# A change to a kernel

A Trainium2 kernel in Tile for eight cores. Each change is traced through the code before it is run; then its result is given, and at the end why.

## The inputs

From the reference program:

~~~python
kernel_name = 'mk_xattn_ffn_d1_seqx_r4_635667'
~~~

The reference program's inputs, by name, type and shape, before any split over the cores:

~~~text
x: bfloat16 [2, 1024, 256]
ctx_1024: bfloat16 [2, 64, 256]
L0_xattn_Wq: bfloat16 [256, 256]
L0_xattn_bq: bfloat16 [256]
L0_xattn_Wk: bfloat16 [256, 256]
L0_xattn_bk: bfloat16 [256]
L0_xattn_Wv: bfloat16 [256, 256]
L0_xattn_bv: bfloat16 [256]
L0_ffn_Wq: bfloat16 [256, 512]
L0_ffn_Wkv: bfloat16 [256, 1024]
L0_ffn_Ws: bfloat16 [256, 8]
L0_ffn_Wo: bfloat16 [8, 64, 256]
L0_ffn_bo: bfloat16 [8, 256]
~~~

## The kernel

This version passes the check below.

~~~python
import numpy as np
import concourse.bass as bass
from concourse import mybir
from concourse.libnrt import PhysicalAddress
from concourse.masks import make_identity
from concourse.replica_groups import (
    get_dma_mask_from_physical,
    logical_to_physical_core_id,
)
AF = mybir.ActivationFunctionType
ALU = mybir.AluOpType
AX = mybir.AxisListType
BF = mybir.dt.bfloat16
F32 = mybir.dt.float32
POOL = mybir.EngineType.Pool
SP = mybir.EngineType.SP
ENGINES = [mybir.EngineType.PE, mybir.EngineType.Activation, mybir.EngineType.DVE, POOL, SP]
EPS = 1e-5
LOW, HIGH = 1e-25, 1e30
SUMS = 8 * 256
CHIP = [list(range(8))]
PAIRS = 4
VC = 260
def input_shard_spec():
    return {
        "x": ("core_a", ("core_b", "hbm"), None),
        "ctx_1024": ("core_a", None, None),
    }
def _place(arm):
    rank = arm.logical % 8
    base = arm.logical - rank
    return rank, [logical_to_physical_core_id(base + q, arm.node_id_4) for q in range(8)]
class _InOrder:
    def __init__(self, tc, engine):
        self._tc, self._engine = tc, engine
    def __getattr__(self, name):
        call = getattr(self._engine, name)
        return lambda *a, **k: self._tc.keep_in_program_order(call(*a, **k))
def kernel(tc, ins, outs):
    nc = tc.nc
    pe, act, dve, pool = (_InOrder(tc, e) for e in (nc.tensor, nc.scalar, nc.vector, nc.gpsimd))
    out = outs[0]
    with (
        tc.sbuf_pool(name="const", bufs=1) as cp,
        tc.sbuf_pool(name="pt", bufs=6) as ptp,
        tc.psum_pool(name="ps", bufs=1) as pp,
    ):
        def sb(shape, name, dt=BF):
            return cp.tile(shape, dt, name=name)
        ctx = sb([64, 256], "ctx")
        x_sb = sb([128, 2, 256], "x_sb")
        wq = sb([128, 2, 256], "wq")
        wk = sb([128, 2, 256], "wk")
        wv = sb([128, 2, 256], "wv")
        bq = sb([128, 2], "bq")
        bv = sb([128, 256], "bv")
        wqf = sb([128, 2, 512], "wqf")
        wkvf = sb([128, 2, 1024], "wkvf")
        ws = sb([128, 2, 8], "ws")
        wo = sb([128, 4, 256], "wo")
        bo = sb([128, 256], "bo")
        pool.memset(bv[:], 0.0)
        pool.memset(bo[:], 0.0)
        for dst, src in (
            (wk, ins["L0_xattn_Wk"][:, :].rearrange("(k p) c -> p k c", p=128)),
            (ctx, ins["ctx_1024"][0]),
            (x_sb, ins["x"][0].rearrange("(p j) c -> p j c", j=2)),
            (wq, ins["L0_xattn_Wq"][:, :].rearrange("(k p) c -> p k c", p=128)),
            (wv, ins["L0_xattn_Wv"][:, :].rearrange("(k p) c -> p k c", p=128)),
            (bq, ins["L0_xattn_bq"][:].rearrange("(k p) -> p k", p=128)),
            (bv[0:1], ins["L0_xattn_bv"][:].unsqueeze(0)),
            *((wkvf[:, k], ins["L0_ffn_Wkv"][k * 128:(k + 1) * 128, :]) for k in range(2)),
            *((wqf[:, k], ins["L0_ffn_Wq"][k * 128:(k + 1) * 128, :]) for k in range(2)),
            (ws, ins["L0_ffn_Ws"][:, :].rearrange("(k p) h -> p k h", p=128)),
            *((wo[:, g], ins["L0_ffn_Wo"][2 * g:2 * g + 2].rearrange("h d e -> (h d) e")) for g in range(4)),
            (bo[0:8], ins["L0_ffn_bo"][:, :]),
        ):
            nc.sync.dma_start(out=dst if isinstance(dst, bass.AP) else dst[:], in_=src)
        eps = sb([128, 1], "eps", F32)
        dve.memset(eps[:], EPS)
        warm = sb([128, 1], "warm")
        act.preload_act_table_set("natural_log_exp_and_others")
        act.activation(warm[:], eps[:], AF.Ln)
        ones = sb([128, 128], "ones")
        dve.memset(ones[:], 1.0)
        ident = sb([128, 128], "ident")
        make_identity(nc, ident[:])
        qT = [sb([128, PAIRS, 128], f"qT{j}") for j in range(2)]
        ko = [sb([128, PAIRS, 128], f"ko{j}") for j in range(2)]
        vo = [sb([128, 2 * VC], f"vo{j}") for j in range(2)]
        kr = [sb([128, 3, PAIRS * 128], f"kr{j}") for j in range(2)]
        vr = [sb([128, 3, 2 * VC], f"vr{j}") for j in range(2)]
        for j in range(2):
            pool.memset(vo[j][:].rearrange("p (b e) -> p b e", e=65)[:, :, 64:65], 1.0)
        every = [sb([128, 8, 256], f"every{j}") for j in range(2)]
        again = [sb([128, 8, 256], f"again{j}") for j in range(2)]
        n_own = sb([1, 16], "n_own", F32)
        n_all = sb([1, 8, 16], "n_all", F32)
        pool.memset(n_own[:], 0.0)
        identf = sb([128, 128], "identf", F32)
        pool.tensor_copy(identf[:], ident[:])
        def ps_s(shape, name, dt=F32):
            return pp.tile(shape, dt, name=name, tag="s", bufs=2)
        def ps_a(i, shape, name, dt=F32):
            return pp.tile(shape, dt, name=name, tag=f"a{i}")
        def ptr(out_ap, in_ap, n=128):
            pe.transpose(out_ap, in_ap, ident[:n, :n])
        def keep_warm(dump, n):
            for _ in range(n):
                pe.matmul(dump, ones[:], ones[:], start=True, stop=True, skip_group_check=True)
        kc_ps = ps_a(3, [128, 512], "kc_ps")
        keep_warm(kc_ps[:, 384:512], 18)
        wkT = sb([128, 2, 256], "wkT")
        wkT_ps = [ps_a(c, [128, 256], f"wkT_ps{c}", BF) for c in range(2)]
        for c in range(2):
            for k in range(2):
                ptr(wkT_ps[c][:, k * 128:(k + 1) * 128], wk[:, k, c * 128:(c + 1) * 128])
        ctxT_ps = ps_a(2, [128, 2, 64], "ctxT_ps", BF)
        for c in range(2):
            ptr(ctxT_ps[:, c], ctx[:, c * 128:(c + 1) * 128], 64)
        act.copy(wkT[:, 0], wkT_ps[0][:])
        dve.tensor_copy(wkT[:, 1], wkT_ps[1][:])
        ctxT = sb([128, 2, 64], "ctxT")
        dve.tensor_copy(ctxT[:], ctxT_ps[:])
        xT_ps = ps_s([128, 2, 256], "xT_ps", BF)
        xT = sb([128, 2, 256], "xT")
        def turn_x(j):
            cols = slice(j * 128, (j + 1) * 128)
            for c in range(2):
                ptr(xT_ps[:, c, cols], x_sb[:, j, c * 128:(c + 1) * 128])
        keep_warm(kc_ps[:, 384:512], 2)
        turn_x(0)
        wqs = sb([128, 2], "wqs", F32)
        wqsb = sb([128, 2, 2], "wqsb")
        junk = sb([128, 256], "junk")
        for k in range(2):
            act.activation(junk[:], wq[:, k], AF.Copy, scale=-1.0, accum_out=wqs[:, k:k + 1])
        pool.tensor_copy(wqsb[:, 0], wqs[:])
        pool.tensor_tensor(wqsb[:, 1], wqs[:], wqsb[:, 0], op=ALU.subtract)
        st = [sb([128, 6], f"st{i}", F32) for i in range(4)]
        mv = sb([128, 4, 2], "mv", F32)
        rst = [sb([128, n], f"rs{i}", F32) for i, n in enumerate((2, 1, 1))]
        rs = [rst[0][:, 0:1], rst[0][:, 1:2], rst[1][:], rst[2][:]]
        def inverse_std(t, i, n):
            act.activation(t, mv[:, i:i + n, 1], AF.Ln, bias=eps[:])
            act.activation(t, t, AF.Exp, scale=-0.5)
        for j in range(2):
            dve.bn_stats(st[j][:], x_sb[:, j])
        kcv = kc_ps[:, 0:128].rearrange("p (m s) -> p m s", m=2)
        for m in range(2):
            for k in range(2):
                pe.matmul(kcv[:, m], wkT[:, k, m * 128:(m + 1) * 128], ctxT[:, k], start=(k == 0), stop=(k == 1))
        kc = sb([128, 2, 2, 64], "kc")
        dve.tensor_copy(kc[:, 0], kcv)
        for j in range(2):
            dve.bn_aggr(mv[:, j], st[j][:])
        dve.tensor_tensor(kc[:, 1], kcv, kc[:, 0], op=ALU.subtract)
        turn_x(1)
        dve.tensor_copy(xT[:], xT_ps[:])
        inverse_std(rst[0][:], 0, 2)
        wvT_ps = ps_s([128, 2, 256], "wvT_ps", BF)
        for k in range(2):
            for c in range(2):
                ptr(wvT_ps[:, c, k * 128:(k + 1) * 128], wv[:, k, c * 128:(c + 1) * 128])
        wvT = sb([128, 2, 256], "wvT")
        m_ps = ps_a(0, [128, 2, 64], "m_ps")
        for half in range(2):
            for m in range(2):
                for k in range(2):
                    pe.matmul(m_ps[:, m], wq[:, k, m * 128:(m + 1) * 128], kc[:, half, k], start=(half + m + k == 0), stop=(half + k == 2), skip_group_check=True)
        bqk_ps = ps_a(1, [128, 2, 64], "bqk_ps")
        for half in range(2):
            for k in range(2):
                pe.matmul(bqk_ps[:, 0], bq[:, k:k + 1].to_broadcast([128, 128]), kc[:, half, k], start=(half + k == 0), stop=(half + k == 2), skip_group_check=True)
        for a, b in ((0, 0), (1, 0), (0, 1)):
            for k in range(2):
                pe.matmul(bqk_ps[:, 1], wqsb[:, a, k:k + 1].to_broadcast([128, 128]), kc[:, b, k], start=False, stop=(b + k == 2), skip_group_check=True)
        m_sb = sb([128, 2, 2, 64], "m_sb")
        dve.tensor_copy(m_sb[:, 0], m_ps[:])
        dve.tensor_tensor(m_sb[:, 1], m_ps[:], m_sb[:, 0], op=ALU.subtract)
        bqk = sb([128, 64], "bqk", F32)
        act.copy(wvT[:], wvT_ps[:])
        act.copy(bqk[:], bqk_ps[:, 0])
        nm = sb([128, 2], "nm", F32)
        t0 = sb([128, 2, 64], "t0", F32)
        pool.tensor_tensor(nm[:], mv[:, 0:2, 0], rst[0][:], op=ALU.mult)
        for j in range(2):
            dve.scalar_tensor_tensor(t0[:, j], bqk_ps[:, 1], nm[:, j:j + 1], bqk[:], op0=ALU.mult, op1=ALU.add)
        vc_ps = ps_a(2, [128, 512], "vc_ps")
        vc = sb([64, 2, 256], "vc")
        t1 = sb([128, 2, 64], "t1", F32)
        nmax = sb([128, 2], "nmax", F32)
        pc = sb([128, 2, 64], "pc")
        pcs = sb([128, 2], "pcs", F32)
        pcr = sb([128, 2], "pcr", F32)
        pcT = sb([64, 2, 128], "pcT")
        x1 = sb([128, 2, 256], "x1", F32)
        x1b = sb([128, 2, 2, 256], "x1b")
        h2 = sb([128, 2, 256], "h2")
        h2T = [sb([128, 2, 128], f"h2T{j}") for j in range(2)]
        mu2 = [mv[:, 2 + j, 0:1] for j in range(2)]
        sc_ps = [ps_a(3 - 3 * j, [128, 64], f"sc_ps{j}") for j in range(2)]
        pe.matmul(vc_ps[:64, 0:256], ones[:, 0:64], bv[:], start=True, stop=False)
        for k in range(2):
            pe.matmul(vc_ps[:64, 0:256], ctxT[:, k], wvT[:, k], start=False, stop=(k == 1))
        for j in range(2):
            for half in range(2):
                for k in range(2):
                    pe.matmul(sc_ps[j][:], xT[:, k, j * 128:(j + 1) * 128], m_sb[:, half, k], start=(half + k == 0), stop=(half + k == 2))
        act.copy(vc[:, 0], vc_ps[:64, 0:256])
        for j in range(2):
            dve.scalar_tensor_tensor(t1[:, j], sc_ps[j][:], rs[j], t0[:, j], op0=ALU.mult, op1=ALU.add)
            dve.tensor_reduce(nmax[:, j:j + 1], t1[:, j], axis=AX.X, op=ALU.max, negate=True)
            act.activation(pc[:, j], t1[:, j], AF.Exp, bias=nmax[:, j:j + 1], accum_out=pcs[:, j:j + 1])
        dve.tensor_tensor(vc[:, 1], vc_ps[:64, 0:256], vc[:, 0], op=ALU.subtract)
        dump = ps_a(1, [128, 512], "dump")
        keep_warm(dump[:, 384:512], 10)
        pcT_ps = [dump[0:64, 0:64].bitcast(BF), ps_s([64, 128], "pcT_ps1", BF)[:]]
        for j in range(2):
            ptr(pcT_ps[j], pc[:, j])
        dve.tensor_copy(pcT[:, 0], pcT_ps[0])
        act.copy(pcT[:, 1], pcT_ps[1])
        for j in range(2):
            dve.reciprocal(pcr[:, j:j + 1], pcs[:, j:j + 1])
        av_ps = [ps_a(2 + j, [128, 256], f"av_ps{j}") for j in range(2)]
        for j in range(2):
            for half in range(2):
                pe.matmul(av_ps[j][:], pcT[:, j], vc[:, half], start=(half == 0), stop=(half == 1))
        wsm_ps = dump[:, 128:136]
        for k in range(2):
            pe.matmul(wsm_ps, ones[:], ws[:, k], start=(k == 0), stop=(k == 1), skip_group_check=True)
        wsf = sb([128, 2, 8], "wsf", F32)
        k_ps = ps_s([128, 4, 128], "k_ps")
        x1T = sb([128, 2, 2, 128], "x1T", F32)
        x1T_ps = [ps_a(0, [128, 2, 128], "x1T_ps0"), ps_s([128, 2, 128], "x1T_ps1")]
        def residual(j):
            dve.scalar_tensor_tensor(x1[:, j], av_ps[j][:], pcr[:, j:j + 1], x_sb[:, j], op0=ALU.mult, op1=ALU.add)
        def moments(j):
            dve.bn_stats(st[2 + j][:], x1[:, j])
            dve.bn_aggr(mv[:, 2 + j], st[2 + j][:])
        def turn_x1(j):
            for c in range(2):
                pe.transpose(x1T_ps[j][:, c], x1[:, j, c * 128:(c + 1) * 128], identf[:])
        z = sb([128, 2, 8], "z", F32)
        ez = sb([128, 2, 8], "ez", F32)
        def logits(j, bank):
            z_ps = ps_a(bank, [128, 8], f"z_ps{j}")
            for k in range(2):
                pe.matmul(z_ps[:], x1T[:, j, k], wsf[:, k], start=(k == 0), stop=(k == 1))
            return z_ps
        def scale(j, z_ps):
            dve.tensor_scalar(z[:, j], z_ps[:], rs[2 + j], None, op0=ALU.mult)
        def turn_h2(j):
            h2T_ps = ps_s([128, 2, 128], f"h2T_ps{j}", BF) if j else ps_a(1, [128, 2, 128], f"h2T_ps{j}", BF)
            for c in range(2):
                ptr(h2T_ps[:, c], h2[:, j, c * 128:(c + 1) * 128])
            dve.tensor_copy(h2T[j][:], h2T_ps[:])
        def project(bank, w, out, j, half, copy):
            ps = bank if isinstance(bank, bass.AP) else ps_a(bank, [128, 2, 128], f"p_ps{bank}")[:]
            for i in range(2):
                for k in range(2):
                    p = 2 * half + i
                    pe.matmul(ps[:, i], w[:, k, p * 128:(p + 1) * 128], h2T[j][:, k], start=(i + k == 0), stop=(k == 1), skip_group_check=True)
            copy(out[j][:, 2 * half:2 * half + 2], ps)
        def project_v(j, g):
            ps = ps_a(1 + g, [128, 256], f"v_ps{j}{g}")
            for k in range(2):
                pe.matmul(ps[:], h2T[j][:, k], wkvf[:, k, 512 + 256 * g:768 + 256 * g], start=(k == 0), stop=(k == 1))
            dve.tensor_copy(vo[j][:, g * VC:(g + 1) * VC].rearrange("p (b e) -> p b e", e=65)[:, :, 0:64], ps[:].rearrange("p (b e) -> p b e", e=64))
        def normalize(j):
            dve.tensor_scalar(h2[:, j], x1[:, j], mu2[j], rs[2 + j], op0=ALU.subtract, op1=ALU.mult)
        residual(0)
        keep_warm(k_ps[:, 2], 6)
        moments(0)
        turn_x1(0)
        keep_warm(k_ps[:, 2], 5)
        inverse_std(rst[1][:], 2, 1)
        act.copy(x1T[:, 0], x1T_ps[0][:])
        residual(1)
        dve.scalar_tensor_tensor(wsf[:], wsm_ps.unsqueeze(1).to_broadcast([128, 2, 8]), -1.0 / 256, ws[:], op0=ALU.mult, op1=ALU.add)
        turn_x1(1)
        act.copy(x1T[:, 1], x1T_ps[1][:])
        keep_warm(k_ps[:, 2], 4)
        dve.bn_stats(st[3][:], x1[:, 1])
        normalize(0)
        dve.bn_aggr(mv[:, 3], st[3][:])
        turn_h2(0)
        inverse_std(rst[2][:], 3, 1)
        z_ps = logits(0, 2)
        normalize(1)
        scale(0, z_ps)
        project(1, wkvf, ko, 0, 0, act.copy)
        project(k_ps[:, 0:2], wkvf, ko, 0, 1, act.copy)
        turn_h2(1)
        project(0, wqf, qT, 0, 0, dve.tensor_copy)
        project(3, wqf, qT, 0, 1, act.copy)
        project(1, wkvf, ko, 1, 0, act.copy)
        project(2, wkvf, ko, 1, 1, dve.tensor_copy)
        units = []
        def own(t, j, pairs):
            units.extend((p, ko[t][:, p], vo[t][:], j) for p in pairs)
        def remote(t, j, pairs, peers=range(3)):
            units.extend((p, kr[t][:, x, p * 128:(p + 1) * 128], vr[t][:, x], j) for p in pairs for x in peers)
        own(0, 0, range(PAIRS))
        own(1, 0, range(PAIRS))
        for pairs in ((0, 1), (2, 3)):
            own(0, 1, pairs)
            own(1, 1, pairs)
        for j in range(2):
            for t in range(2):
                remote(t, j, range(PAIRS - j))
        remote(0, 1, (3,))
        remote(1, 1, (3,))
        last = {(u[0], u[3]): i for i, u in enumerate(units)}
        groups = [range(i, i + 4) for i in range(0, len(units), 4)]
        s_of, e_of = {}, {}
        def scores(i):
            s = s_of[i] = ps_s([128, 2, 4, 128], "s")
            for n, u in enumerate(groups[i]):
                p, k, v, j = units[u]
                for h in range(2):
                    r = slice(h * 64, (h + 1) * 64)
                    pe.matmul(s[:, h, n], k[r], qT[j][r, p], start=True, stop=True)
        def exps(i):
            e = e_of[i] = ptp.tile([128, 2, 4, 128], BF, name="e")
            act.activation(e[:], s_of.pop(i)[:], AF.Exp, scale=0.125)
        acc = [None] * 3
        opened = set()
        def acc_of(p, j):
            return acc[j][:, p] if p < 3 else acc[2][:, j]
        def values(i):
            e = e_of.pop(i)
            for n, u in enumerate(groups[i]):
                p, k, v, j = units[u]
                va = v[:, p * 130:(p + 1) * 130].rearrange("p (h e) -> p h e", h=2)
                bank = j if p < 3 else 2
                for h in range(2):
                    pe.matmul(acc_of(p, j)[:, h], e[:, h, n], va[:, h], start=bank not in opened, stop=(u == last[p, j]), skip_group_check=True)
                    opened.add(bank)
        hs = sb([128, 2, 8], "hs", F32)
        hsb = sb([128, 2, 8], "hsb")
        hsT = sb([128, 2, 128], "hsT")
        pool.memset(hsT[:], 0.0)
        def head_scores():
            sg = sb([128, 2, 8], "sg", F32)
            dve.tensor_scalar(ez[:], ez[:], 1.0, None, op0=ALU.add)
            dve.reciprocal(sg[:], ez[:])
            top = sb([128, 2, 8], "top", F32)
            rest = sb([128, 2, 8], "rest", F32)
            for j in range(2):
                dve.max(top[:, j], sg[:, j])
            dve.memset(top[:, :, 3:8], 2.0)
            for j in range(2):
                dve.match_replace(out=rest[:, j], in_to_replace=top[:, j], in_values=sg[:, j], imm_value=-1.0)
            dve.scalar_tensor_tensor(hs[:], rest[:], 0.0, sg[:], op0=ALU.is_lt, op1=ALU.mult)
            dve.tensor_copy(hsb[:], hs[:])
        def turn_scores():
            hsT_ps = ps_a(1, [8, 2, 128], "hsT_ps", BF)
            for j in range(2):
                ptr(hsT_ps[:, j], hsb[:, j])
            dve.tensor_copy(hsT[0:8], hsT_ps[:])
        cnt = sb([128, 2, 2], "cnt", F32)
        onesf = sb([128, 1], "onesf", F32)
        pool.memset(onesf[:], 1.0)
        def count(n_ps, cols, first=True, final=True):
            for i, col in enumerate(cols):
                pe.matmul(n_ps, col, onesf[:], start=(first and i == 0), stop=(final and i == len(cols) - 1), skip_group_check=True)
        q_s = sb([128, 128], "q_s")
        k_s = sb([128, 8, 128], "k_s")
        v_s = sb([128, 8, 130], "v_s")
        h_s = sb([128, 2], "h_s", F32)
        w_s = sb([128, 256], "w_s")
        s_sb = sb([128, 1024], "slow_s", F32)
        e_sb = sb([128, 1024], "slow_e")
        eT = sb([128, 8, 128], "slow_eT")
        st_s = sb([128, 3], "slow_st", F32)
        o_s = sb([128, 2, 64], "slow_o")
        oT_s = sb([128, 128], "slow_oT")
        y_s = sb([128, 256], "slow_y", F32)
        def slow(j):
            open_s = ps_a(3, [128, 256], f"open_s{j}")
            pe.matmul(open_s[:], hsT[:, j], bo[:], start=True, stop=True)
            dve.tensor_tensor(y_s[:], open_s[:], x1[:, j], op=ALU.add)
            with tc.For_i(0, PAIRS) as p:
                pool.tensor_copy(q_s[:].unsqueeze(1), qT[j][:, bass.ds(p, 1)])
                pool.tensor_copy(h_s[:], hs[:, j, bass.ds(p * 2, 2)])
                pool.tensor_copy(w_s[:].unsqueeze(1), wo[:, bass.ds(p, 1)])
                for t in range(2):
                    pool.tensor_copy(k_s[:, t:t + 1], ko[t][:, bass.ds(p, 1)])
                    pool.tensor_copy(v_s[:, t], vo[t][:, bass.ds(p * 130, 130)])
                    pool.tensor_copy(k_s[:, 2 + 3 * t:5 + 3 * t], kr[t][:, :, bass.ds(p * 128, 128)])
                    pool.tensor_copy(v_s[:, 2 + 3 * t:5 + 3 * t], vr[t][:, :, bass.ds(p * 130, 130)])
                for h in range(2):
                    r = slice(h * 64, (h + 1) * 64)
                    for c in range(2):
                        sl_ps = ps_a(1, [128, 512], f"sl_ps{j}{h}{c}")
                        pe.matmul(sl_ps[:], q_s[r], k_s[r, c * 4:(c + 1) * 4], start=True, stop=True)
                        dve.tensor_copy(s_sb[:, c * 512:(c + 1) * 512], sl_ps[:])
                    dve.tensor_reduce(st_s[:, 0:1], s_sb[:], axis=AX.X, op=ALU.max)
                    dve.tensor_scalar(st_s[:, 0:1], st_s[:, 0:1], -0.125, None, op0=ALU.mult)
                    act.activation(e_sb[:], s_sb[:], AF.Exp, bias=st_s[:, 0:1], scale=0.125, accum_out=st_s[:, 1:2])
                    eT_ps = ps_a(1, [128, 8, 128], f"eT_ps{j}{h}", BF)
                    for i in range(8):
                        ptr(eT_ps[:, i], e_sb[:, i * 128:(i + 1) * 128])
                    dve.tensor_copy(eT[:], eT_ps[:])
                    so_ps = ps_a(3, [128, 64], f"so_ps{j}{h}")
                    for i in range(8):
                        pe.matmul(so_ps[:], eT[:, i], v_s[:, i, h * 65:h * 65 + 64], start=(i == 0), stop=(i == 7))
                    dve.reciprocal(st_s[:, 2:3], st_s[:, 1:2])
                    dve.tensor_tensor(st_s[:, 2:3], st_s[:, 2:3], h_s[:, h:h + 1], op=ALU.mult)
                    dve.tensor_scalar(o_s[:, h], so_ps[:], st_s[:, 2:3], None, op0=ALU.mult)
                oT_ps = ps_a(1, [128, 128], f"oT_ps{j}", BF)
                ptr(oT_ps[:], o_s[:].rearrange("p h e -> p (h e)"))
                dve.tensor_copy(oT_s[:], oT_ps[:])
                sy_ps = ps_a(3, [128, 256], f"sy_ps{j}")
                pe.matmul(sy_ps[:], oT_s[:], w_s[:], start=True, stop=True)
                dve.tensor_tensor(y_s[:], sy_ps[:], y_s[:], op=ALU.add)
            dve.tensor_copy(y[j][:], y_s[:])
        o2 = [sb([128, PAIRS, 2, 64], f"o2{j}") for j in range(2)]
        o2T = [sb([128, PAIRS, 128], f"o2T{j}") for j in range(2)]
        y = [sb([128, 256], f"y{j}") for j in range(2)]
        def weigh(j, p, n=1, late=False):
            a = acc[j][:, p:p + n] if p < 3 else acc[2][:, j:j + 1]
            ok = sb([128, 2, n, 2], f"ok{j}{p}", F32)
            hw = hs[:, j, 2 * p:2 * (p + n)].rearrange("p (n h) -> p n h", h=2)
            w = sb([128, n, 2], f"w{j}{p}", F32)
            dve.reciprocal(w[:], a[:, :, :, 64])
            dve.tensor_scalar(ok[:, 0], a[:, :, :, 64], LOW, None, op0=ALU.is_gt)
            dve.tensor_tensor(w[:], w[:], hw, op=ALU.mult)
            dve.tensor_tensor(o2[j][:, p:p + n], a[:, :, :, 0:64], w[:].unsqueeze(3).to_broadcast([128, n, 2, 64]), op=ALU.mult)
            def counts():
                dve.scalar_tensor_tensor(ok[:, 1], a[:, :, :, 64], HIGH, ok[:, 0], op0=ALU.is_lt, op1=ALU.mult, accum_out=cnt[:, j, p // 3:p // 3 + 1])
            if late:
                return counts
            counts()
        def turn(j, p, n=1, copy=dve.tensor_copy):
            o2T_ps = ps_a(2 if p == 3 else 1, [128, n, 128], f"o2T_ps{j}{p}", BF)
            for i in range(n):
                ptr(o2T_ps[:, i], o2[j][:, p + i].rearrange("p h e -> p (h e)"))
            copy(o2T[j][:, p:p + n], o2T_ps[:])
        y_ps = [None, None]
        def open_y(j):
            if j == 0:
                y_ps[0] = ps_a(3, [128, 256], "y_ps0")[:]
                pe.matmul(y_ps[0], hsT[:, 0], bo[:], start=True, stop=False, skip_group_check=True)
                for i in range(2):
                    pe.matmul(y_ps[0], ident[:], x1b[:, i, 0], start=False, stop=False, skip_group_check=True)
                return
            y_ps[1] = [ps_s([128, 128], "y_ps10"), ps_a(3, [128, 128], "y_ps11")]
            for c in range(2):
                cols = slice(c * 128, (c + 1) * 128)
                pe.matmul(y_ps[1][c][:], hsT[:, 1], bo[:, cols], start=True, stop=False, skip_group_check=True)
                for i in range(2):
                    pe.matmul(y_ps[1][c][:], ident[:], x1b[:, i, 1, cols], start=False, stop=False, skip_group_check=True)
        def project_y(j, p):
            if j == 0:
                pe.matmul(y_ps[0], o2T[0][:, p], wo[:, p], start=False, stop=(p == PAIRS - 1), skip_group_check=True)
                return
            for c in range(2):
                pe.matmul(y_ps[1][c][:], o2T[1][:, p], wo[:, p, c * 128:(c + 1) * 128], start=False, stop=(p == PAIRS - 1), skip_group_check=True)
        def add_up(j):
            if j == 0:
                act.copy(y[0][:], y_ps[0])
                return
            act.copy(y[1][:, 0:128], y_ps[1][0][:])
            dve.tensor_copy(y[1][:, 128:256], y_ps[1][1][:])
        def send(cc, j, dst, sems):
            for arm in tc.SwitchCoreId([POOL], n=256):
                r, phys = _place(arm)
                if r:
                    sem = sems[0] if r < 4 else sems[-1]
                    cc.remote_dma_fused([
                        bass.RemoteDMATransfer(
                            dma_engine_mask=get_dma_mask_from_physical(phys[r], phys[0]),
                            srcs=[y[j][:]],
                            dsts=[bass.Dst(dst[:, r, :], rid=arm.pa.rid, pnc=PhysicalAddress.from_phys(phys[0]).pnc, write_sem=sem.sem)],
                        )
                    ])
        rows = out[:, :, :].flatten().rearrange("(r p j f) -> j p r f", r=8, p=128, j=2)
        def store(cc, j, src, sems):
            near, far = slice(1, 4), slice(4, 8)
            parts = ((near, 3 * 16), (far, 4 * 8)) if len(sems) == 2 else ((slice(1, 8), 3 * 16 + 4 * 8),)
            for (part, n), sem in zip(parts, sems):
                cc.wait_inc(sem, n, acquire=[src[:, part]])
                nc.sync.dma_start(out=rows[j, :, part], in_=src[:, part])
        scores(0)
        exps(0)
        project(0, wqf, qT, 1, 0, dve.tensor_copy)
        scores(1)
        project(3, wqf, qT, 1, 1, dve.tensor_copy)
        project_v(0, 0)
        scores(2)
        project_v(0, 1)
        scores(3)
        project_v(1, 0)
        project_v(1, 1)
        pieces = []
        for j in range(2):
            pieces.append((kr[j][:], ko[j][:].rearrange("p g n -> p (g n)")))
        for j in range(2):
            pieces.extend((vr[j][:, :, g * VC:(g + 1) * VC], vo[j][:, g * VC:(g + 1) * VC]) for g in range(2))
        with tc.collective(replica_groups=CHIP, shared_outs=[dst for dst, _ in pieces], sems=len(pieces)) as cc:
            for arm in tc.SwitchCoreId([POOL], n=256):
                r, phys = _place(arm)
                first = r - r % 4
                mask = 0xFFFF
                for q in range(first, first + 4):
                    mask &= get_dma_mask_from_physical(phys[r], phys[q])
                assert mask == 0xFFFF
                for (dst, src), sem in zip(pieces, cc.sems):
                    dsts = [
                        bass.Dst(
                            dst[:, (r - q) % 4 - 1],
                            rid=arm.pa.rid,
                            pnc=PhysicalAddress.from_phys(phys[q]).pnc,
                            write_sem=sem.sem,
                        )
                        for q in range(first, first + 4)
                        if q != r
                    ]
                    cc.remote_dma_fused([bass.RemoteDMATransfer(dma_engine_mask=mask, srcs=[src], dsts=dsts)])
            for (dst, _), sem in zip(pieces, cc.sems):
                cc.wait_inc(sem, 48, acquire=[dst])
        for j in range(2):
            pool.tensor_copy(x1b[:, 0, j], x1[:, j])
            pool.tensor_tensor(x1b[:, 1, j], x1[:, j], x1b[:, 0, j], op=ALU.subtract)
        n = len(groups)
        assert n == 16
        acc[0] = ps_a(3, [128, 3, 2, 65], "acc0")
        acc[1] = ps_a(2, [128, 3, 2, 65], "acc1")
        acc[2] = ps_a(0, [128, 2, 2, 65], "acc2")
        done = 0
        def values_to(i):
            nonlocal done
            while done < i:
                values(done)
                done += 1
        upto = {2: 2, 4: 4, 5: 5, 7: 7, 8: 8, 9: 10, 10: 11, 11: 12, 12: 13, 13: 14}
        for i in range(1, 14):
            exps(i)
            if i == 8:
                act.activation(ez[:], z[:], AF.Exp, scale=-1.0)
            if i > 1:
                scores(i + 2)
            values_to(upto.get(i, done))
            if i == 3:
                scale(1, logits(1, 1))
            if i == 8:
                head_scores()
            if i == 9:
                weigh(0, 0, 3)
                weigh(0, 3)
            if i == 10:
                turn_scores()
            if i == 11:
                open_y(0)
            if i == 12:
                turn(0, 0, 4)
        exps(14)
        exps(15)
        values_to(15)
        for p in range(PAIRS):
            project_y(0, p)
        add_up(0)
        counts = weigh(1, 0, 3, late=True)
        shared = [t[:] for t in every + again] + [n_all[:]]
        with tc.collective(replica_groups=CHIP, shared_outs=shared, sems=7, stream="rows") as cc:
            for arm in tc.SwitchCoreId([POOL, SP], n=256):
                if _place(arm)[0] == 0:
                    nc.sync.dma_start(out=rows[0, :, 0], in_=y[0][:])
                    cc.wait_entry_barrier(synchronizes=shared)
                    store(cc, 0, every[0], cc.sems[0:2])
            send(cc, 0, every[0], cc.sems[0:2])
            values_to(16)
            weigh(1, 3)
            counts()
            turn(1, 0, 3, act.copy)
            open_y(1)
            turn(1, 3)
            for p in range(3):
                project_y(1, p)
            project_y(1, 3)
            n_ps = ps_a(1, [1, 1], "n_ps")
            count(n_ps[:], [cnt[:, j, i:i + 1] for j in range(2) for i in range(2)])
            add_up(1)
            send(cc, 1, every[1], cc.sems[2:4])
            dve.tensor_copy(n_own[:, 0:1], n_ps[:])
            cc.remote_dma_broadcast_einops(n_all[:], n_own[:], remote_sem=cc.sems[4], repeat="R p f -> S p R f")
            for arm in tc.SwitchCoreId([POOL, SP], n=256):
                if _place(arm)[0] == 0:
                    nc.sync.dma_start(out=rows[1, :, 0], in_=y[1][:])
                    store(cc, 1, every[1], cc.sems[2:4])
            cc.wait_inc(cc.sems[4], 16, acquire=[n_all[:]])
            n_sum = sb([1, 1], "n_sum", F32)
            n_int = sb([1, 1], "n_int", mybir.dt.int32)
            dve.tensor_reduce(n_sum[:], n_all[:, :, 0], axis=AX.X, op=ALU.add)
            dve.tensor_copy(n_int[:], n_sum[:])
            n_reg = nc.values_load(n_int[0:1, 0:1], engines=ENGINES, min_val=0, max_val=8 * SUMS)
            with tc.If(n_reg < 8 * SUMS, preferred_fallthrough_block=False):
                for j in range(2):
                    slow(j)
                    send(cc, j, again[j], cc.sems[5 + j:6 + j])
                for arm in tc.SwitchCoreId([POOL, SP], n=256):
                    if _place(arm)[0] == 0:
                        for j in range(2):
                            nc.sync.dma_start(out=rows[j, :, 0], in_=y[j][:])
                            store(cc, j, again[j], cc.sems[5 + j:6 + j])
~~~

## The check

Each version is built for the chip and then run in the instruction-level simulator with its race detector on. The run must end, and the outputs must be finite and agree with the reference within bounds. A version can fail by a data race, a semaphore race, a deadlock, NaN or inf, wrong values, a read of memory that it has not written, or a refusal by the build. The simulator fills memory that was never written with NaN and refuses most reads of bytes that still belong to an earlier tile. Tile gives a tile its slot at its first write; tiles of one tag take their slots in the order in which the code first writes them, while other ready work may be reordered; a deadlock over slots is found when the kernel is built.

## Change 1, to the kernel above

~~~diff
--- before.py
+++ after.py
@@ -303,7 +303,7 @@
             units.extend((p, kr[t][:, x, p * 128:(p + 1) * 128], vr[t][:, x], j) for p in pairs for x in peers)
         own(0, 0, range(PAIRS))
         own(1, 0, range(PAIRS))
-        for pairs in ((0, 1), (2, 3)):
+        for pairs in ((0, 1), (2,)):
             own(0, 1, pairs)
             own(1, 1, pairs)
         for j in range(2):
@@ -311,6 +311,8 @@
                 remote(t, j, range(PAIRS - j))
         remote(0, 1, (3,))
         remote(1, 1, (3,))
+        own(0, 1, (3,))
+        own(1, 1, (3,))
         last = {(u[0], u[3]): i for i, u in enumerate(units)}
         groups = [range(i, i + 4) for i in range(0, len(units), 4)]
         s_of, e_of = {}, {}
@@ -535,7 +537,7 @@
             while done < i:
                 values(done)
                 done += 1
-        upto = {2: 2, 4: 4, 5: 5, 7: 7, 8: 8, 9: 10, 10: 11, 11: 12, 12: 13, 13: 14}
+        upto = {2: 2, 4: 3, 5: 5, 7: 6, 8: 8, 9: 10, 11: 12, 13: 14}
         for i in range(1, 14):
             exps(i)
             if i == 8:
@@ -549,20 +551,22 @@
                 head_scores()
             if i == 9:
                 weigh(0, 0, 3)
-                weigh(0, 3)
             if i == 10:
                 turn_scores()
-            if i == 11:
+                weigh(0, 3)
+            if i == 12:
                 open_y(0)
-            if i == 12:
                 turn(0, 0, 4)
         exps(14)
         exps(15)
         values_to(15)
-        for p in range(PAIRS):
+        counts = weigh(1, 0, 3, late=True)
+        for p in range(2):
+            project_y(0, p)
+        values_to(16)
+        for p in range(2, PAIRS):
             project_y(0, p)
         add_up(0)
-        counts = weigh(1, 0, 3, late=True)
         shared = [t[:] for t in every + again] + [n_all[:]]
         with tc.collective(replica_groups=CHIP, shared_outs=shared, sems=7, stream="rows") as cc:
             for arm in tc.SwitchCoreId([POOL, SP], n=256):
@@ -571,7 +575,6 @@
                     cc.wait_entry_barrier(synchronizes=shared)
                     store(cc, 0, every[0], cc.sems[0:2])
             send(cc, 0, every[0], cc.sems[0:2])
-            values_to(16)
             weigh(1, 3)
             counts()
             turn(1, 0, 3, act.copy)
~~~

### Trace

1. The diff, hunk by hunk.
- `for pairs in ((0, 1), (2,)):` takes the j=1, p=3 own units out of the early list. It alters `units`, and so which `ko`/`kr`/`vo`/`vr` slices each group reads.
- `own(0, 1, (3,))` and `own(1, 1, (3,))` are appended at the end. They read `ko[t]` and `vo[t]` and accumulate in `acc[2][:, 1]` (tag a0).
- `upto` loses keys 10 and 12, and changes 4 to 3 and 7 to 6. It touches the `e` slots (6 bufs) and when each group is accumulated.
- `weigh(0, 3)` moves from trip 9 to trip 10. `open_y(0)` (tag a3) moves from 11 to 12.
- `weigh(1, 0, 3, late=True)` moves ahead of `project_y(0, ...)`, and `values_to(16)` moves from inside the rows collective to between the `project_y` calls.

2. The unit list by hand. `own(0, 0)` gives units 0-3 and `own(1, 0)` gives 4-7. Pairs (0, 1) at j=1 give 8-11. Pairs (2,) give only 12 and 13, where the old code gave 12-15. Remote j=0, t=0 is 4 pairs by 3 peers, so 14-25; t=1 is 26-37. Remote j=1 over `range(3)` is 38-46 for t=0 and 47-55 for t=1. Remote p=3 is 56-58 and 59-61. The appended own units are 62 and 63. The total is 64, so `assert n == 16` holds with groups of four.

3. Is each `last` entry still right? It is rebuilt from the new list. For j=0 the last units lie at or below 37, in group 9 (36-39). For j=1, p=0..2 the last is at most 55, in group 13. For (3, 1) the last is 63, in group 15. `stop` follows these indices, so no stale stop flag is left.

4. Are the accumulators complete before they are weighed? `weigh(0, 0, 3)` at trip 9 follows `values_to(10)`, which covers group 9. `weigh(0, 3)` at trip 10 is later still. `weigh(1, 0, 3, late=True)` follows `values_to(15)`, covering group 14, beyond group 13. `weigh(1, 3)` follows the moved `values_to(16)`. All four see final sums.

5. Does `acc[2][:, 1]` start correctly? Its bank is first opened by unit 3 (p=3, j=0) with `start=True`, which puts bank 2 in `opened`. Unit 56 then comes with start False. The Trainium skill's PSUM page states that the first flagged matmul clears the bits of the whole 2 KiB bank and that a later unflagged one overwrites where the bit is clear. The j=1 columns have had no other matmul, so unit 56 overwrites and later units add. Closed by that rule.

6. Do the six `e` slots suffice? At trip 4 `done` is 3, so groups 3 and 4 are live and `exps(5)` makes three. At trip 7 `done` goes to 6 after `exps(7)` has run with 5, 6, 7 live. At trip 12 groups 12 only remain; after trip 13 `done` is 14 and `exps(14)`, `exps(15)` follow. The count never passes six. The two `s` slots keep the order scores(i+2) after exps(i), so group i's slot is free.

7. Tag order after the moves. `y_ps0` takes a3 at trip 12, after `acc0` (a3) was weighed at trip 9 with `counts()` run at once. `turn(0, 0, 4)` uses a1, after `hsT_ps` from trip 10. `o2[0][:, 3]` comes from `weigh(0, 3)` at trip 10, before that turn. `acc1` on a2 is last read by `counts()`, printed before `turn(1, 3)` takes a2. `y_ps11` takes a3 after `add_up(0)` has read `y_ps0`. No cycle appears here.

8. What does group 3 now read, and when? Group 3 is `range(12, 16)`. Units 12 and 13 are own, p=2. Units 14 and 15 come from `remote(0, 0, ...)`, p=0, x=0 and 1, so their `k` is `kr[0][:, 0, 0:128]` and `kr[0][:, 1, 0:128]`. The old units 14 and 15 were own pairs reading `ko`.

9. Where is `scores(3)` issued? The printed lines are `scores(2)`, `project_v(0, 1)`, `scores(3)`, `project_v(1, 0)`, `project_v(1, 1)`, then `pieces = []` and the first `with tc.collective(replica_groups=CHIP, shared_outs=...)`. In it, `pe.matmul(s[:, h, n], k[r], qT[j][r, p], ...)` reads `kr[0]` for n = 2 and 3, in both halves.

10. Who writes `kr[0]` before that? It is made by `sb([128, 3, PAIRS * 128], f"kr{j}")` with no memset; the memsets there touch `vo`, not `kr`. Its only writers are the peers' `remote_dma_fused` transfers inside that collective, taken up by `cc.wait_inc(sem, 48, acquire=[dst])`, which comes later in the code. The loop skips `scores` at trip 1 (`if i > 1`), so group 3's scores are issued only at this early place and are not repeated later.

11. Could reordering put the read after the arrival? `pe` is wrapped in `keep_in_program_order`, and Tile derives dependencies from the order of the code: a read before a write is a write-after-read edge, which makes the collective's use of `kr[0]` wait for the read, not the reverse. So the matmul meets a `kr[0]` tile that has had no first write, hence no slot or NaN bytes. This happens on all eight cores on every schedule.

12. The value side of group 3 reads `vr[0]` at trip 5, through `values_to(5)`, after the collective's waits. That side is sound; only the score side reads early.

13. Weighing. The accumulator order, slots and tags hold. The certain fault is the read of `kr[0]` in `scores(3)` ahead of its only writer. NaN through `exps(3)` would be a consequence of the same read, met afterwards. The forecast is a read of memory never written, reported at that read or when the build meets it.

Verdict before the run: it reads memory that it has not written, or goes out of bounds (chance of passing: 3 in 100).

### Result

The version read memory that it had not written, or went out of bounds.

~~~text
concourse.bass_interp.WorkerFailure: Worker process crashed during simulation: 1 (exit code 1), 2 (exit code 1), 3 (exit code 1), 4 (exit code 1), 5 (exit code 1), 6 (exit code 1), 7 (exit code 1), 8 (exit code 1)
Worker 1 raised RuntimeError: Attempt to read data for sbuf tensor kr0_152 (id: 28) accessed memory that's uninitialized
(The other workers' errors are in this exception's `raised`, and on stderr.)
~~~

## Trying a fix

Steps 8 to 11 found it: `kr0_152` is the tile `kr0`, and unit 14, now in group 3, makes `scores(3)` read it before the collective. A repair can issue group 3's scores after those arrivals, leaving the own units last; trip 1 of the loop offers that place.

~~~diff
--- before.py
+++ after.py
@@ -494,5 +494,4 @@
         scores(2)
         project_v(0, 1)
-        scores(3)
         project_v(1, 0)
         project_v(1, 1)
@@ -543,6 +542,5 @@
             if i == 8:
                 act.activation(ez[:], z[:], AF.Exp, scale=-1.0)
-            if i > 1:
-                scores(i + 2)
+            scores(i + 2)
             values_to(upto.get(i, done))
             if i == 3:
~~~

`scores(3)` now comes after `cc.wait_inc` with `acquire=[dst]`, so its reads of `kr[0]` wait for the peers. The `project_v` matmuls that feed the sends precede it on `pe`, so no cycle forms. Its `s` slot is freed by `exps(1)`, just ahead. At most three `e` tiles are live. The remaining risk is a fault in the moved weighing or tag order that the first failure hid; the recount shows none. Chance of passing: 90 in 100.

The patched version passed the check.

The run confirms that group 3's scores may stand after the arrivals; the patched version was not run on a chip. It cures the fault and keeps every hunk of the change, though no run tested a hunk alone. What it gives up is the early place of group 3. The scores of units 12 and 13 now also stand after the waits in the code, but they read only own keys and come before unit 14's on `pe`, so they do not wait for the transfers; the scores of units 14 and 15 do, and `exps(3)` with them. No other early group reads `kr` or `vr`.

## Why change 1 failed

The deciding rule comes from the check: unwritten bytes may as a rule not be read by a plain matmul such as those of `scores(3)`. `cc.wait_inc` holds this core's later reads and writes of `dst`, but it cannot hold a read placed before it. Before the change, own units filled indices 12 to 15 and remote ones began at 16, in group 4, scored at trip 2. A chip would be harmed (not run): it would score bytes sitting there before the peers' keys are acquired.

The trace in hindsight. Steps 8 to 10 decided it and hold. Recounted, the list still has 64 units and 16 groups, with the remote ones from 14 to 61.

Step 11 left open "no slot or NaN bytes", and step 13 left open "or when the build meets it". The message settles both: a named sbuf tensor was read during simulation and was uninitialized. The pass of the patched version agrees with steps 2 to 7 and 12, since it keeps the new unit order, the new `upto` and the moved weighing. Step 11's claim that the collective's use waits for the early read was not tested by either run, and the verdict does not need it.

To carry over. When a change reorders a work list that is cut into fixed-size groups, recount which entries land in each group issued before a collective, and check that none reads a buffer which only that collective fills.
